# A change to a kernel

A Trainium2 kernel in raw Bass for eight cores. Each change is traced through the code before it is run; then its result is given, and at the end why.

## The inputs

From the reference program:

~~~python
kernel_name = 'mk_seq_postln_d1_jaxref_1024_f4214c'
def setup_inputs(seed: int = 0):
    np.random.seed(seed)
    _w = jnp.asarray
    def _L0_attn_setup():
        import jax, jax.numpy as jnp
        import numpy as np
        INV_SQRT2 = 0.7071067811865476
        def _haar_wavedec(x, level):
            details = []
            a = x
            for _ in range(level):
                e, o = (a[:, :, 0::2, :], a[:, :, 1::2, :])
                details.append((e - o) * INV_SQRT2)
                a = (e + o) * INV_SQRT2
            return [a] + details[::-1]
        def _haar_idwt_step(a, d):
            e = (a + d) * INV_SQRT2
            o = (a - d) * INV_SQRT2
            B, H, Lh, Dh = a.shape
            return jnp.stack([e, o], axis=3).reshape(B, H, 2 * Lh, Dh)
        key = jax.random.key(seed)
        ks = jax.random.split(key, 6)
        B, L, D, H, M = (8, 4096, 1024, 16, 3)
        Dh = D // H
        return {'query': jax.random.normal(ks[0], (B, L, D), jnp.float32), 'W_qkv': jax.random.normal(ks[1], (3 * D, D), jnp.float32) * 0.02, 'b_qkv': jnp.zeros((3 * D,), jnp.float32), 'W_out': jax.random.normal(ks[2], (D, D), jnp.float32) * 0.02, 'b_out': jnp.zeros((D,), jnp.float32), 'weight_q': jax.random.normal(ks[3], (H, M, Dh), jnp.float32), 'weight_v': jax.random.normal(ks[4], (H, M, Dh), jnp.float32)}
    _L0_attn_in = _L0_attn_setup()
    def _L0_ffn_setup():
        import jax, jax.numpy as jnp
        import numpy as np
        DIM = 1024
        HIDDEN = 3072
        SCALE = 1.0 / 127.0
        def _dequant(w_int, dtype):
            return w_int.astype(dtype) * jnp.asarray(SCALE, dtype)
        key = jax.random.key(seed)
        k_x, k_g, k_u, k_d = jax.random.split(key, 4)
        x = jax.random.normal(k_x, (4, 2048, DIM), dtype=jnp.float32)
        w_gate = jax.random.randint(k_g, (HIDDEN, DIM), -127, 128, dtype=jnp.int32)
        w_up = jax.random.randint(k_u, (HIDDEN, DIM), -127, 128, dtype=jnp.int32)
        w_down = jax.random.randint(k_d, (DIM, HIDDEN), -127, 128, dtype=jnp.int32)
        return {'x': x, 'w_gate': w_gate, 'w_up': w_up, 'w_down': w_down}
    _L0_ffn_in = _L0_ffn_setup()
    _d = {
        "L0_attn_query": _L0_attn_in["query"],
        "L0_attn_W_qkv": _L0_attn_in["W_qkv"],
        "L0_attn_b_qkv": _L0_attn_in["b_qkv"],
        "L0_attn_W_out": _L0_attn_in["W_out"],
        "L0_attn_b_out": _L0_attn_in["b_out"],
        "L0_attn_weight_q": _L0_attn_in["weight_q"],
        "L0_attn_weight_v": _L0_attn_in["weight_v"],
        "L0_ffn_w_gate": _L0_ffn_in["w_gate"],
        "L0_ffn_w_up": _L0_ffn_in["w_up"],
        "L0_ffn_w_down": _L0_ffn_in["w_down"],
    }
    _x0 = _d["L0_attn_query"]
    _d["L0_attn_query"] = jax.random.normal(jax.random.fold_in(jax.random.key(seed), 1), (2, 8192, 1024), dtype=_x0.dtype)
    del _x0
    return _d
~~~

## The kernel

This version passes the check below. Parts that the changes do not touch are left out, as marked.

~~~python
import numpy as np
import concourse.bass as bass
import concourse.mybir as mybir
from concourse.bass_utils import run_bass_kernel_spmd
F32 = mybir.dt.float32
BF16 = mybir.dt.bfloat16
I32 = mybir.dt.int32
I8 = mybir.dt.int8
U8 = mybir.dt.uint8
AF = mybir.ActivationFunctionType
ALU = mybir.AluOpType
NCORES = 8
D = 1024
TOK = 2048
NCH = 8
NG = 4
TG = 512
HCN = 24
NQ = 12
# ... lines 20 to 37 stand in the diff
GU_A = {"g": 6, "u": 2}
GU_B = {"g": 7, "u": 3}
GU_C = {"g": 4, "u": 0}
GU_D = {"g": 5, "u": 1}
HO = tuple(range(0, 11)) + tuple(range(12, 23)) + (11, 23)
def _gu_done(j, name):
# ... lines 44 to 58 stand in the diff
    _resv = nc.alloc_sbuf_tensor("resv", [128, AB], U8)
    BASE = nc.lookup_mloc(_resv).addr
    def at32(name, off, n):
        return nc.alloc_sbuf_tensor_at(name, [128, n], F32, offset=BASE + off).ap()
# ... lines 63 to 106 stand in the diff
              "M7": xblk(1, 0), "N6": xblk(0, 1)}
    w_at = {"M5": 0, "M3": 1, "Q4": 2, "N6": 3, "M7": 4, "N2": 5, "M1": 6}
    def part(j, i):
        o = D * ((1, 2, 0), (0, 1, 2))[j // NQ][i // 2] + TG * (i % 2)
        return yb[:, o:o + TG]
    def w_form(j, m, u):
        o = 1024 * w_at[m] + 512 * u
        return wslot[j % 2][:, o:o + 512]
# ... lines 115 to 136 stand in the diff
    s_ag = S("bn_aggr")
    s_rs = S("rstd")
    s_x1 = S("x1n")
    s_tr = S("x1_transposed")
    s_x1T = S("x1T")
# ... lines 142 to 144 left out
    s_wf = S("w_sum")
# ... lines 146 to 156 left out
    s_yn = S("y_norm")
# ... lines 158 to 179 stand in the diff
                e.dma_start(out=y_d[128 * t:128 * (t + 1), :], in_=ybt(NT + t)).then_inc(s_yst[(NT + t) % NY], 16)
            else:
                for n in range(2):
                    e.wait_ge(s_yn, t + 1 + n)
                    e.dma_start(out=y_d[128 * t:128 * (t + 1), TG * n:TG * (n + 1)],
                                in_=ybt(NT + t)[:, TG * n:TG * (n + 1)]).then_inc(s_yst[(NT + t) % NY], 16)
        for i in range(NY):
            n_st = len([t for t in range(NT) if (NT + t) % NY == i]) + (1 if (2 * NT - 1) % NY == i else 0)
# ... lines 188 to 209 stand in the diff
                e.wait_ge(s_gu, _gu_done(j - 2, "N6u"))
# ... lines 211 to 217 stand in the diff
            e.tensor_tensor(out=xblk(1, 0), in0=xblk(1, 0), in1=xblk(1, 1), op=ALU.add).then_inc(s_xp, 1)
# ... lines 219 to 249 stand in the diff
                x_sums(1)
            wgu_load(j)
# ... lines 252 to 296 stand in the diff
            o = pb[6 + t % 2].bitcast(BF16)
            for kk in range(8):
# ... lines 299 to 324 stand in the diff
                bank, opens = GU_A[u], True
            elif m == "N2":
                bank, opens = GU_B[u], True
            elif m == "M3":
                bank, opens = GU_A[u], False
            elif m == "Q4":
                bank, opens = GU_B[u], False
            elif m == "N6":
                bank, opens = GU_D[u], False
            else:
                bank, opens = GU_C[u], False
            w = w_form(j, m, 0 if u == "g" else 1)
            x = x_form[m]
            for kk in range(4):
                mm = e.matmul(pb[bank], w[:, 128 * kk:128 * (kk + 1)], x[:, kk, :],
                              start=(opens and kk == 0), stop=(kk == 3), skip_group_check=True)
            mm.then_inc(s_gu, 1)
        def quad(j):
# ... lines 343 to 351 stand in the diff
            e.wait_ge(s_wf, 3 * j + 2)
# ... lines 353 to 359 stand in the diff
            product(j, "M5u")
            if q == 0 and hh == 1:
# ... lines 362 to 365 left out
            if q == 0:
                e.wait_ge(s_xt, 2 * hh + 2)
            product(j, "M1g")
            product(j, "M3g")
            if q == 0:
                e.wait_ge(s_xp, 3 * hh + 1)
# ... lines 372 to 374 left out
            if q == 0:
                e.wait_ge(s_xp, 3 * hh + 2)
            e.wait_ge(s_z, 2 * j + 1)
            product(j, "M7g")
            if q == 0:
                e.wait_ge(s_xp, 3 * hh + 3)
# ... lines 381 to 386 left out
        for hh in range(2):
# ... lines 388 to 391 left out
            for tt in range(8):
                t = 8 * hh + tt
                for n in range(2):
                    if tt >= 3:
                        e.wait_ge(s_y2, 2 * (t - 3) + n + 1)
                    elif tt == 0 and n == 0:
                        e.wait_ge(s_silu, 4 * NQ * (hh + 1))
                    for i, hc in enumerate(HO):
                        if tt == 0 and n == 0:
                            if i == 0:
                                e.wait_ge(s_h, 4 * NQ * (hh + 1) - 4)
                            if i == HCN - 2:
                                e.wait_ge(s_h, 4 * NQ * (hh + 1))
                        mm = e.matmul(pb[_down_bank(t, n)],
                                      h[:, hc * 1024 + 128 * tt:hc * 1024 + 128 * (tt + 1)],
                                      wd[:, D * hc + TG * n:D * hc + TG * (n + 1)],
                                      start=(i == 0), stop=(i == HCN - 1))
                    mm.then_inc(s_dn, 1)
                if hh == 0 and tt < 4:
# ... lines 411 to 432 stand in the diff
                         bias=cons[:, 0:1], scale=1.0).then_inc(s_rs, 1)
            e.wait_ge(s_rs, 2 * L + 1)
            e.activation(out=rs[:, L % 2:L % 2 + 1], in_=rs[:, L % 2:L % 2 + 1], func=AF.Exp,
                         bias=0.0, scale=-0.5).then_inc(s_rs, 1)
        def x1T_evict(t):
            e.wait_ge(s_tr, t + 1)
# ... lines 439 to 452 stand in the diff
                e.wait_ge(s_w, 2 * j - 1 + i)
            e.activation(out=part(j, i), in_=pb[GU_A["gu"[i]]], func=AF.Copy, bias=0.0, scale=1.0).then_inc(s_p5, 1)
        def corner_copy(j, i):
# ... lines 456 to 462 stand in the diff
                e.wait_ge(s_fin, 4 * j - 3 + (1, 0, 3, 2)[i])
                if i >= 2:
                    e.wait_ge(s_h, 4 * j - 5 + i)
            e.activation(out=part(j, 2 + i), in_=pb[(GU_A, GU_B)[i % 2][u]], func=AF.Copy,
                         bias=0.0, scale=1.0).then_inc(s_cp, 1)
        def z_copy(j, i):
            u = "gu"[i]
            e.wait_ge(s_gu, _gu_done(j, "M1" + u))
# ... lines 471 to 477 stand in the diff
        def silu(j, i, bank):
            if j > 0:
                e.wait_ge(s_h, 4 * (j - 1) + i + 1)
            e.activation(out=sg[i], in_=pb[bank], func=AF.Silu, bias=0.0, scale=S_DEQ).then_inc(s_silu, 1)
        for hh in range(2):
            for q in range(NQ):
                j = NQ * hh + q
# ... lines 485 to 498 left out
            for tt in range(8):
                if hh == 0 and tt < 4:
                    x1T_evict(8 + 2 * tt)
# ... lines 502 to 579 stand in the diff
        def y_norm(t):
            normalise(NT + t, ybt(NT + t), 0, D, s_yn)
        def w_sum(j, i):
            w = wslot[j % 2].rearrange("p (s f) -> p s f", f=1024)
            if i == 0:
                e.wait_ge(s_wgu[j % 2], 32 * (j // 2 + 1))
                if j >= 2:
                    e.wait_ge(s_gu, _gu_done(j - 2, "N6u"))
                e.tensor_tensor(out=w[:, 4:6], in0=w[:, 0:4:3], in1=w[:, 2:3].to_broadcast([128, 2, 1024]),
                                op=ALU.add).then_inc(s_wf, 1)
            elif i == 1:
                e.wait_ge(s_wf, 3 * j + 1)
                e.tensor_tensor(out=w[:, 0:4:3], in0=w[:, 0:4:3], in1=w[:, 1:2].to_broadcast([128, 2, 1024]),
                                op=ALU.add).then_inc(s_wf, 1)
            else:
                e.tensor_tensor(out=w[:, 6], in0=w[:, 1], in1=w[:, 2], op=ALU.subtract).then_inc(s_wf, 1)
        def x_sum(hh, i):
            e.wait_ge(s_x1T, 8 * (hh + 1))
            if hh == 1:
                e.wait_ge(s_gu, _gu_done(NQ - 1, "N6u"))
            e.tensor_tensor(out=tx[i], in0=xblk(0, i), in1=xblk(1, 1),
                            op=ALU.subtract if i else ALU.add).then_inc(s_xt, 1)
        def w_pre(j, i):
# ... lines 603 to 609 left out
            e.tensor_tensor(out=pb[GU_C[u]], in0=pb[GU_B[u]], in1=part(j, i), op=ALU.subtract).then_inc(s_w, 1)
        def final(j, i):
# ... lines 612 to 614 left out
            bank = pb[(GU_C, GU_D)[i % 2][u]]
            e.tensor_tensor(out=bank, in0=bank, in1=part(j, 2 + 2 * (i // 2) + 1 - i % 2),
                            op=ALU.subtract).then_inc(s_fin, 1)
        def h_mult(j, i):
# ... lines 619 to 624 left out
            else:
                e.wait_ge(s_fin, 4 * j + i + 1)
# ... lines 627 to 648 stand in the diff
                w_pre(j, 0)
                if q > 0:
                    h_mult(j - 1, 3)
                elif hh == 0:
                    x1_norm(NT - 1)
# ... lines 654 to 656 left out
                if q < NQ - 1:
                    for i in range(3):
                        w_sum(j + 1, i)
                final(j, 0)
                final(j, 1)
                if q == 0 and hh == 1:
# ... lines 663 to 667 left out
                h_mult(j, 2)
# ... lines 669 to 677 stand in the diff
                    e.scalar_tensor_tensor(out=ybt(NT + t)[:, TG * n:TG * (n + 1)], in0=pb[_down_bank(t, n)],
                                           scalar=S_DEQ2, in1=x1n[:, D * t + TG * n:D * t + TG * (n + 1)],
                                           op0=ALU.mult, op1=ALU.add).then_inc(s_y2, 1)
                stats(NT + t, s_y2)
                if t == 7:
                    continue
                if t < NT - 1:
# ... lines 685 to 704 left out
def _host_pack(inputs):
    w_qkv = np.asarray(inputs["L0_attn_W_qkv"], dtype=np.float32)
    b_qkv = np.asarray(inputs["L0_attn_b_qkv"], dtype=np.float32)
    w_out = np.asarray(inputs["L0_attn_W_out"], dtype=np.float32)
    b_out = np.asarray(inputs["L0_attn_b_out"], dtype=np.float32)
    wq_w = np.asarray(inputs["L0_attn_weight_q"], dtype=np.float32)
    wv_w = np.asarray(inputs["L0_attn_weight_v"], dtype=np.float32)
# ... lines 712 to 716 left out
    wo = np.ascontiguousarray(w_out.T).reshape(NCH, 128, D)
    def _to_i8(a):
        assert a.dtype == np.int32 and a.dtype.byteorder in ("=", "<")
        return np.ascontiguousarray(a.view(np.int8)[..., 0::4])
    wg_p = _pack_lhsT(np.ascontiguousarray(w_gate.T), HCN)
    wu_p = _pack_lhsT(np.ascontiguousarray(w_up.T), HCN)
    gu = np.stack([wg_p, wu_p], axis=1).reshape(2, NQ, 2, 128, 2, 512)
    wgu = _to_i8(np.ascontiguousarray(np.stack(
        [gu[i, :, g, :, k] for i, k in ((0, 1), (0, 0), (1, 1), (1, 0)) for g in range(2)],
# ... lines 726 to 736 stand in the diff
def kernel(**inputs):
# ... lines 738 to 750 stand in the diff
~~~

## The check

Each version is built for the chip and then run in the instruction-level simulator with its race detector on. The run must end, and the outputs must be finite and agree with the reference within bounds. A version can fail by a data race, a semaphore race, a deadlock, NaN or inf, wrong values, a read of memory that it has not written, or a refusal by the build. The simulator fills memory that was never written with NaN and refuses most reads of bytes that still belong to an earlier tile.

## Change 1, to the kernel above

~~~diff
--- before.py
+++ after.py
@@ -20,18 +20,19 @@
 S_DEQ = 1.0 / 127.0
 S_DEQ2 = S_DEQ * S_DEQ
 EPS = 1e-5
-NMIX = 16
 NT = 16
-NXR = 12
 NY = 3
-LAG = 4
-def _halves(ap_, blk):
-    v = ap_.rearrange("p (b i) -> p b i", i=blk)
-    return v[:, :, 0:blk // 2], v[:, :, blk // 2:blk]
-def _blk(ap_, i):
-    return ap_.rearrange("p (b i) -> p b i", i=i)
+NINV = 6
+NB = 32
+C_L1 = 2.0 ** -1.5
+C_L2 = 2.0 ** -3.0
+C_L3 = 2.0 ** -4.5
+BLOCKS = ([(0, 0), (1, 0), (0, 1), (1, 1)] + [(c, u) for c in range(2, NCH) for u in (0, 1)]
+          + [(c, u) for c in range(NCH) for u in (2, 3)])
+def _tiles(ap_):
+    return ap_.rearrange("p (t i) -> p t i", i=128)
 def _wout_bank(t, n):
-    return 2 * t + n if t < 4 else 2 * (t % 3) + n
+    return (4 if t <= 6 else (4, 0, 2)[t % 3]) + n
 def _down_bank(t, n):
     return (4, 2, 0)[(t % 8) % 3] + n
 GU_ORDER = ("M5g", "N2g", "M5u", "N2u", "M1g", "M3g", "Q4g", "M1u", "M7g", "N6g", "M3u", "Q4u", "M7u", "N6u")
@@ -44,15 +45,14 @@
     return 14 * j + GU_ORDER.index(name) + 1
 def _build_nc():
     nc = bass.Bass("TRN2", target_bir_lowering=False)
-    x_d = nc.dram_tensor("x", [128, NCH * TOK], F32, kind="ExternalInput").ap()
     xn_d = nc.dram_tensor("xn", [TOK, D], F32, kind="ExternalInput").ap()
     wq_d = nc.dram_tensor("wq", [NCH, 128, 8 * 128], F32, kind="ExternalInput").ap()
     wv_d = nc.dram_tensor("wv", [NCH, 128, 8 * 128], F32, kind="ExternalInput").ap()
     wo_d = nc.dram_tensor("wo", [NCH, 128, D], F32, kind="ExternalInput").ap()
     wgu_d = nc.dram_tensor("wgu", [NQ, 128, 8 * 512], I8, kind="ExternalInput").ap()
     wd_d = nc.dram_tensor("wd", [128, HCN * D], I8, kind="ExternalInput").ap()
-    wfeat_d = nc.dram_tensor("wfeat", [D, 6], F32, kind="ExternalInput").ap()
-    biasp_d = nc.dram_tensor("biasp", [D, 2], F32, kind="ExternalInput").ap()
+    wfeat_d = nc.dram_tensor("wfeat", [128, NCH * 6], F32, kind="ExternalInput").ap()
+    biasp_d = nc.dram_tensor("biasp", [128, NCH * 2], F32, kind="ExternalInput").ap()
     bout_d = nc.dram_tensor("bout", [1, D], F32, kind="ExternalInput").ap()
     y_d = nc.dram_tensor("y", [TOK, D], F32, kind="ExternalOutput").ap()
     AB = 212800
@@ -63,44 +63,43 @@
     def at16(name, off, n):
         return nc.alloc_sbuf_tensor_at(name, [128, n], BF16, offset=BASE + off).ap()
     cons = at32("t_cons", 0, 16)
-    bias3 = at32("t_bias", 64, 16).rearrange("p (c k) -> p c k", k=2)
-    wf3 = at32("t_wfeat", 128, 48).rearrange("p (c k) -> p c k", k=6)
-    al3 = at32("t_alpha", 320, 32).rearrange("p (c k) -> p c k", k=4)
+    bias = at32("t_bias", 64, 16)
+    bias3 = bias.rearrange("p (c k) -> p c k", k=2)
+    wfeat = at32("t_wfeat", 128, 48)
+    wf3 = wfeat.rearrange("p (c k) -> p c k", k=6)
+    al3 = at32("t_alpha", 320, 24).rearrange("p (c k) -> p c k", k=3)
     ident = at16("t_ident", 448, 128)
     bst = at32("t_bst", 704, 2 * 12)
     mv = at32("t_mv", 832, 2 * 2)
     rs = at32("t_rs", 864, 2)
-    yb = at32("t_yb", 1024, NY * D)
-    o_X = 1024 + 4 * NY * D
-    X = at32("t_X", o_X, NCH * TOK)
-    xr = at32("t_xr", o_X, NXR * D)
-    h = at16("t_h", o_X, HCN * 1024)
-    o_mix = o_X + 65536
-    mix = at16("t_mix", o_mix, NCH * TOK)
-    wo = at16("t_wo", o_mix + 32768, NCH * D)
-    wd = at16("t_wd", o_mix, HCN * D)
-    o_xb = o_mix + 49152
-    xbf = at16("t_xbf", o_xb, NCH * TOK)
-    x1T = at16("t_x1T", o_xb, NCH * 1024).rearrange("p (k t) -> p k t", t=1024)
-    o_q = o_xb + 32768
-    qv = at16("t_qv", o_q, 2 * TOK)
-    s1 = at16("t_s1", o_q + 8192, 2048)
-    d1 = at16("t_d1", o_q + 12288, 2048)
-    s2 = at16("t_s2", o_q + 16384, 1024)
-    d2 = at16("t_d2", o_q + 18432, 1024)
-    s3 = at16("t_s3", o_q + 20480, 512)
-    d3 = at16("t_d3", o_q + 21504, 512)
-    slab = at16("t_slab", o_q + 22528, 4 * 1024)
-    x1n = at16("t_x1n", o_q, NT * D)
-    o_t = o_q + 32768
+    bq8 = at32("t_bq", 880, NCH)
+    bv8 = at32("t_bv", 912, NCH)
+    o_h = 1024
+    h = at16("t_h", o_h, HCN * 1024)
+    xr = at32("t_xr", o_h, NT * D)
+    wd = at16("t_wd", o_h + 49152, HCN * D)
+    mix = at16("t_mix", o_h + 65536, NCH * TOK)
+    o_x1T = o_h + 98304
+    x1T = at16("t_x1T", o_x1T, NCH * 1024).rearrange("p (k t) -> p k t", t=1024)
+    xbf = at16("t_xbf", o_x1T, 4 * D)
+    o_x1n = o_x1T + 16384
+    x1n = at16("t_x1n", o_x1n, NT * D)
+    xh = at16("t_xh", o_x1n, 2 * NCH * 1024).rearrange("p (s k t) -> p s k t", k=NCH, t=1024)
+    o_w = o_x1n + 32768
+    wslot = [at16("t_w0", o_w, 7168), at16("t_w1", o_w + 14336, 7168)]
+    slab = at16("t_slab", o_w, 16 * 1024)
+    o_t = o_w + 28672
     tx = [at16(f"t_tx{i}", o_t + 4096 * i, 2048).rearrange("p (k t) -> p k t", t=TG) for i in range(3)]
+    qb = at16("t_q", o_t + 4096, 4 * TG)
+    pr = at16("t_p", o_t + 8192, 2 * 1024)
     o_s = o_t + 12288
-    sg = [at32("t_sg0", o_s, TG), at32("t_sg1", o_s + 2048, TG),
-          at32("t_sg2", o_X + 49152 + 14336, TG), at32("t_sg3", o_xb + 16384 + 14336, TG)]
-    assert o_s + 4096 <= AB
-    wslot = [at16("t_w0", o_X + 49152, 7168), at16("t_w1", o_xb + 16384, 7168)]
-    qt = qv[:, 0:TOK]
-    vt = qv[:, TOK:2 * TOK]
+    sg = [at32(f"t_sg{i}", o_s + 2048 * i, TG) for i in range(4)]
+    a2 = at16("t_a2", o_s, 256).rearrange("p (t i) -> p t i", i=32)
+    a1 = at16("t_a1", o_s + 512, 512).rearrange("p (t i) -> p t i", i=64)
+    wo = at16("t_wo", o_s + 4096, NCH * D)
+    yb = at32("t_yb", o_s + 8192, NY * D)
+    haar = at16("t_haar", o_s + 20480, 128)
+    assert o_s + 20480 + 256 <= AB
     def xblk(kb, gi):
         return x1T[:, 4 * kb:4 * kb + 4, TG * gi:TG * (gi + 1)]
     x_form = {"M5": xblk(1, 1), "N2": xblk(0, 0), "M1": tx[0], "M3": tx[1], "Q4": tx[2],
@@ -115,22 +114,22 @@
     pb = [nc.alloc_psum_tensor(f"pb{i}", [128, 512], F32).ap() for i in range(8)]
     S = nc.alloc_semaphore
     s_memset = S("memset")
+    s_haar = S("haar_matrix")
     s_ident = S("ident")
-    s_isq = S("isq")
-    s_cons = S("cons")
     s_alpha = S("alpha")
     s_wfeat = S("wfeat_load")
     s_bias = S("bias_load")
-    s_x = [S(f"xload{c}") for c in range(NCH)]
-    s_castA = S("cast_act")
-    s_castV = S("cast_dve")
-    s_slab = [S(f"slab{i}") for i in range(4)]
+    s_x = [S(f"xload{t}") for t in range(NT)]
+    s_cast = S("x_cast")
+    s_hm = S("haar_mm")
+    s_hev = S("haar_evicted")
+    s_slab = [S(f"slab{i}") for i in range(16)]
     s_proj = S("proj")
-    s_ev = S("proj_evicted")
+    s_q = S("q_evicted")
+    s_pv = S("qv_product")
     s_mix = S("mix_step")
     s_wo = [S(f"woload{i}") for i in range(NCH)]
-    s_xr = [S(f"xres{i}") for i in range(NXR)]
-    s_xb = [S(f"xresbias{i}") for i in range(NXR)]
+    s_xb = [S(f"xresbias{t}") for t in range(NT)]
     s_wout = S("wout")
     s_y1 = S("y1")
     s_bn = S("bn_part")
@@ -158,22 +157,29 @@
     s_yst = [S(f"ystore{i}") for i in range(NY)]
     def ybt(t):
         return yb[:, D * (t % NY):D * (t % NY + 1)]
+    def xrt(t):
+        return xr[:, D * t:D * (t + 1)]
+    def xbft(t):
+        return xbf[:, D * (t % 4):D * (t % 4 + 1)]
+    def slabt(c, si):
+        return slab[:, 1024 * (2 * c + si):1024 * (2 * c + si + 1)]
+    def q_buf(b):
+        return _tiles(qb[:, TG * (b % 4):TG * (b % 4 + 1)])
+    def p_buf(c, half):
+        return _tiles(pr[:, 1024 * ((c + half) % 2):1024 * ((c + half) % 2 + 1)])
     def sync_prog(e):
-        e.dma_start(out=wf3, in_=wfeat_d.rearrange("(c p) k -> p c k", p=128)).then_inc(s_wfeat, 16)
-        e.dma_start(out=bias3, in_=biasp_d.rearrange("(c p) k -> p c k", p=128)).then_inc(s_bias, 16)
-        for c in range(4):
-            e.dma_start(out=X[:, c * TOK:(c + 1) * TOK],
-                        in_=x_d[:, c * TOK:(c + 1) * TOK]).then_inc(s_x[c], 16)
-        e.wait_ge(s_castA, 4)
-        e.wait_ge(s_castV, 4)
-        for t in range(NT):
-            if t < NXR:
-                if t % 2 == 0:
-                    e.wait_ge(s_proj, 8 * (t // 2 + 1))
-            else:
-                e.wait_ge(s_y1, 2 * (t - NXR) + 2)
-            e.dma_start(out=xr[:, D * (t % NXR):D * (t % NXR + 1)],
-                        in_=xn_d[128 * t:128 * (t + 1), :]).then_inc(s_xr[t % NXR], 16)
+        def x_load(t):
+            e.dma_start(out=xrt(t), in_=xn_d[128 * t:128 * (t + 1), :]).then_inc(s_x[t], 16)
+        for t in range(4):
+            x_load(t)
+        e.dma_start(out=wfeat, in_=wfeat_d).then_inc(s_wfeat, 16)
+        e.dma_start(out=bias, in_=biasp_d).then_inc(s_bias, 16)
+        for t in range(4, 8):
+            x_load(t)
+        for c in range(2, 6):
+            e.wait_ge(s_slab[2 * c + 1], 16)
+            x_load(2 * c + 4)
+            x_load(2 * c + 5)
         for t in range(NT):
             if t < NT - 1:
                 e.wait_ge(s_yn, t + 1)
@@ -188,22 +194,25 @@
             e.wait_ge(s_yst[i], 16 * n_st)
     def pool_prog(e):
         e.memset(cons[:, 0:1], EPS).then_inc(s_memset, 1)
-        e.memset(cons[:, 5:6], 0.5).then_inc(s_memset, 1)
-        def slab_load(i):
-            c, kind = i // 2, i % 2
-            if i >= 4:
-                e.wait_ge(s_proj, 8 * (c - 2) + 4 * kind + 4)
-            src = (wq_d, wv_d)[kind][c]
-            e.dma_start(out=slab[:, 1024 * (i % 4):1024 * (i % 4 + 1)], in_=src).then_inc(s_slab[i % 4], 16)
+        def slab_load(c):
+            e.dma_start(out=slabt(c, 0), in_=wq_d[c]).then_inc(s_slab[2 * c], 16)
+            e.dma_start(out=slabt(c, 1), in_=wv_d[c]).then_inc(s_slab[2 * c + 1], 16)
+        def haar_diag(n, cols, pattern, off, sign):
+            e.wait_ge(s_haar, n)
+            e.affine_select(out=cols, in_=cols, pattern=pattern, compare_op=ALU.not_equal, fill=sign,
+                            base=-off, channel_multiplier=1).then_inc(s_haar, 1)
         def wo_load(kk):
             e.dma_start(out=wo[:, D * kk:D * (kk + 1)], in_=wo_d[kk]).then_inc(s_wo[kk], 16)
         def bias_add(t):
-            e.wait_ge(s_xr[t % NXR], 16 * (t // NXR + 1))
-            e.dma_start(out=xr[:, D * (t % NXR):D * (t % NXR + 1)], in_=bout_d.to_broadcast([128, D]),
-                        accum_op=ALU.add).then_inc(s_xb[t % NXR], 16)
+            e.wait_ge(s_x[t], 16)
+            e.wait_ge(s_cast, t + 1)
+            e.dma_start(out=xrt(t), in_=bout_d.to_broadcast([128, D]),
+                        accum_op=ALU.add).then_inc(s_xb[t], 16)
         def wgu_load(j):
             w = wslot[j % 2]
-            if j >= 2:
+            if j < 2:
+                e.wait_ge(s_proj, (48, 60)[j])
+            else:
                 e.wait_ge(s_gu, _gu_done(j - 2, "Q4u"))
             e.dma_start(out=w[:, 0:3072], in_=wgu_d[j % NQ][:, 0:3072]).then_inc(s_wgu[j % 2], 16)
             if j >= 2:
@@ -211,7 +220,9 @@
             e.dma_start(out=w[:, 3072:4096], in_=wgu_d[j % NQ][:, 3072:4096]).then_inc(s_wgu[j % 2], 16)
         def x_sums(hh):
             e.wait_ge(s_x1T, 8 * (hh + 1))
-            if hh == 1:
+            if hh == 0:
+                e.wait_ge(s_mix, NINV * 16)
+            else:
                 e.wait_ge(s_gu, _gu_done(NQ - 1, "N6u"))
             e.tensor_tensor(out=tx[2], in0=xblk(1, 0), in1=xblk(0, 0), op=ALU.subtract).then_inc(s_xp, 1)
             e.wait_ge(s_xp, 3 * hh + 1)
@@ -219,31 +230,30 @@
             e.wait_ge(s_xt, 2 * hh + 2)
             e.tensor_tensor(out=xblk(0, 1), in0=xblk(0, 0), in1=xblk(0, 1), op=ALU.add).then_inc(s_xp, 1)
         slab_load(0)
-        slab_load(1)
-        for c in range(4, NCH):
-            e.dma_start(out=X[:, c * TOK:(c + 1) * TOK],
-                        in_=x_d[:, c * TOK:(c + 1) * TOK]).then_inc(s_x[c], 16)
-        slab_load(2)
-        slab_load(3)
+        e.memset(haar, 0.0).then_inc(s_haar, 1)
+        for k in range(2):
+            haar_diag(1 + k, haar[:, 64:128], [[-1, 64]], 64 * k, 1.0 - 2.0 * k)
+        for k in range(4):
+            haar_diag(3 + k, haar[:, 32:64], [[-1, 32]], 32 * k, 1.0 - 2.0 * (k % 2))
+        for k in range(4):
+            haar_diag(7 + k, haar[:, 0:32].rearrange("p (s g) -> p s g", g=16), [[0, 2], [-1, 16]], 32 * k, 1.0)
+        for k in range(4):
+            haar_diag(11 + 2 * k, haar[:, 0:16], [[-1, 16]], 32 * k + 16, 1.0)
+            haar_diag(12 + 2 * k, haar[:, 16:32], [[-1, 16]], 32 * k + 16, -1.0)
+        for c in range(1, NCH):
+            slab_load(c)
         e.memset(ident, 1.0).then_inc(s_ident, 1)
         e.wait_ge(s_ident, 1)
         e.affine_select(out=ident, in_=ident, pattern=[[-1, 128]], compare_op=ALU.is_equal, fill=0.0,
                         base=0, channel_multiplier=1).then_inc(s_ident, 1)
-        wo_load(0)
-        wo_load(1)
-        for c in range(2, NCH):
-            slab_load(2 * c)
-            slab_load(2 * c + 1)
-            wo_load(c)
-            bias_add(2 * (c - 2))
-            bias_add(2 * (c - 2) + 1)
-        e.wait_ge(s_castA, 4)
-        e.wait_ge(s_castV, 4)
+        for kk in range(NCH):
+            wo_load(kk)
+        for t in range(10):
+            bias_add(t)
         wgu_load(0)
-        e.wait_ge(s_proj, 64)
+        for t in range(10, NT):
+            bias_add(t)
         wgu_load(1)
-        for t in range(NXR, NT):
-            bias_add(t)
         x_sums(0)
         for j in range(2, 2 * NQ):
             if j == NQ + 2:
@@ -252,45 +262,73 @@
             if j < 6:
                 q = j - 2
                 e.wait_ge(s_wout, 2 * NT)
+                e.wait_ge(s_x1, NT)
                 e.dma_start(out=wd[:, 6 * D * q:6 * D * (q + 1)],
                             in_=wd_d[:, 6 * D * q:6 * D * (q + 1)]).then_inc(s_wd, 16)
     def tensor_prog(e):
-        for kk in range(8):
-            e.wait_ge(s_castV if kk % 2 else s_castA, kk // 2 + 1)
+        def haar_mm(t):
+            e.wait_ge(s_cast, t + 1)
+            for i in range(2):
+                k = 2 * t + i
+                if k >= 4:
+                    e.wait_ge(s_hev, k - 3)
+                for kk in range(4):
+                    f = 128 * (4 * i + kk)
+                    mm = e.matmul(pb[4 + k % 4][:, 128 * kk:128 * (kk + 1)], xbft(t)[:, f:f + 128], haar,
+                                  start=True, stop=True, skip_group_check=True)
+                mm.then_inc(s_hm, 1)
+        def proj(b):
+            c, u = BLOCKS[b]
+            e.wait_ge(s_hev, 8 * (u + 1))
             for si in range(2):
-                if kk == 0:
-                    e.wait_ge(s_slab[si], 16)
-                for g in range(NG):
-                    mm = e.matmul(pb[4 * si + g], slab[:, 1024 * si + 128 * kk:1024 * si + 128 * (kk + 1)],
-                                  xbf[:, kk * TOK + g * TG:kk * TOK + (g + 1) * TG],
+                e.wait_ge(s_slab[2 * c + si], 16)
+                if b >= 2:
+                    if si == 0:
+                        e.wait_ge(s_q, 4 * (b - 1))
+                    else:
+                        e.wait_ge(s_pv, 2 * (b - 1))
+                for kk in range(8):
+                    mm = e.matmul(pb[2 * (b % 2) + si], slabt(c, si)[:, 128 * kk:128 * (kk + 1)],
+                                  xh[:, u // 2, kk, TG * (u % 2):TG * (u % 2 + 1)],
                                   start=(kk == 0), stop=(kk == 7))
-                    if kk == 7:
-                        mm.then_inc(s_proj, 1)
-        for c in range(1, NCH):
-            for si in range(2):
-                i = 2 * c + si
-                e.wait_ge(s_slab[i % 4], 16 * (i // 4 + 1))
-                w = slab[:, 1024 * (i % 4):1024 * (i % 4 + 1)]
-                for g in range(NG):
-                    n = 8 * c + 4 * si + g
-                    e.wait_ge(s_ev, n - 7 if n < 12 else n - 3)
-                    for kk in range(8):
-                        mm = e.matmul(pb[n % 4], w[:, 128 * kk:128 * (kk + 1)],
-                                      xbf[:, kk * TOK + g * TG:kk * TOK + (g + 1) * TG],
-                                      start=(kk == 0), stop=(kk == 7))
-                    mm.then_inc(s_proj, 1)
+                mm.then_inc(s_proj, 1)
         def wout_mm(t, n, ks):
             for kk in ks:
                 mm = e.matmul(pb[_wout_bank(t, n)], mix[:, kk * TOK + 128 * t:kk * TOK + 128 * (t + 1)],
                               wo[:, D * kk + TG * n:D * kk + TG * (n + 1)],
-                              start=(kk == 0), stop=(kk == 7))
+                              start=(kk == 0), stop=(kk == 7), skip_group_check=True)
             return mm
+        def wout(t):
+            if t == 0:
+                e.wait_ge(s_mix, NINV * 8)
+                for kk in range(NCH):
+                    e.wait_ge(s_wo[kk], 16)
+            for n in range(2):
+                if t == 0:
+                    e.wait_ge(s_hev, 2 * NT)
+                elif t <= 6:
+                    e.wait_ge(s_y1, 2 * (t - 1) + n + 1)
+                elif t <= 8:
+                    e.wait_ge(s_q, 4 * (t + 24))
+                    e.wait_ge(s_pv, 2 * (t + 24))
+                else:
+                    e.wait_ge(s_y1, 2 * (t - 3) + n + 1)
+                if t == 8:
+                    e.wait_ge(s_mix, NINV * 15)
+                    wout_mm(t, n, range(7))
+                else:
+                    wout_mm(t, n, range(8)).then_inc(s_wout, 1)
+            if t == 8:
+                e.wait_ge(s_mix, NINV * 16)
+                for n in range(2):
+                    wout_mm(t, n, (7,)).then_inc(s_wout, 1)
         def transposes(t):
             e.wait_ge(s_x1, t + 1)
             if t >= 2:
                 e.wait_ge(s_x1T, t - 1)
             else:
-                e.wait_ge(s_y1, 7 + t)
+                e.wait_ge(s_hev, 2 * NT)
+                e.wait_ge(s_ident, 2)
             if t in (8, 9):
                 e.wait_ge(s_fin, 4 * NQ - 2)
                 e.wait_ge(s_silu, 4 * NQ)
@@ -299,26 +337,30 @@
                 mm = e.transpose(o[:, 128 * kk:128 * (kk + 1)], x1n[:, D * t + 128 * kk:D * t + 128 * (kk + 1)],
                                  ident)
             mm.then_inc(s_tr, 1)
-        e.wait_ge(s_mix, NMIX * 7)
-        for kk in range(7):
-            e.wait_ge(s_wo[kk], 16)
+        e.wait_ge(s_haar, 19)
         for t in range(4):
-            for n in range(2):
-                if 2 * t + n < 4:
-                    e.wait_ge(s_ev, 61 + 2 * t + n)
-                wout_mm(t, n, range(7))
-        e.wait_ge(s_mix, NMIX * 8)
-        e.wait_ge(s_wo[7], 16)
-        for t in range(4):
-            for n in range(2):
-                wout_mm(t, n, (7,)).then_inc(s_wout, 1)
-        e.wait_ge(s_ident, 2)
-        for t in range(4, NT):
-            for n in range(2):
-                e.wait_ge(s_y1, 2 * (t - 3) + n + 1)
-                wout_mm(t, n, range(8)).then_inc(s_wout, 1)
-            if t < 8 + LAG:
-                transposes(t - LAG)
+            haar_mm(t)
+        proj(0)
+        haar_mm(4)
+        haar_mm(5)
+        proj(1)
+        haar_mm(6)
+        haar_mm(7)
+        for b in range(2, 16):
+            proj(b)
+            if b in (5, 7, 9, 11):
+                haar_mm(b + 3)
+                haar_mm(b + 4)
+        for c in range(NCH):
+            proj(16 + 2 * c)
+            proj(17 + 2 * c)
+            wout(c)
+            if c >= 2:
+                transposes(c - 2)
+        for t in range(8, NT):
+            wout(t)
+            if t < 10:
+                transposes(t - 2)
         def product(j, name):
             m, u = name[0:2], name[2]
             if m == "M5":
@@ -343,9 +385,7 @@
             hh, q = j // NQ, j % NQ
             if q == 0:
                 e.wait_ge(s_x1T, 8 * (hh + 1))
-                if hh == 0:
-                    e.wait_ge(s_y1, 28)
-                else:
+                if hh == 1:
                     e.wait_ge(s_y2, 15)
             else:
                 e.wait_ge(s_silu, 4 * j)
@@ -353,7 +393,9 @@
             product(j, "M5g")
             product(j, "N2g")
             if q == 0:
-                if hh == 1:
+                if hh == 0:
+                    e.wait_ge(s_y1, 30)
+                else:
                     e.wait_ge(s_y2, 15)
             else:
                 e.wait_ge(s_cp, 4 * j)
@@ -411,22 +453,27 @@
                     transposes(8 + 2 * tt)
                     transposes(9 + 2 * tt)
     def scalar_prog(e):
-        e.wait_ge(s_memset, 2)
-        e.activation(out=cons[:, 5:6], in_=cons[:, 5:6], func=AF.Sqrt, bias=0.0, scale=1.0).then_inc(s_isq, 1)
-        for c in range(0, NCH, 2):
-            e.wait_ge(s_x[c], 16)
-            e.activation(out=xbf[:, c * TOK:(c + 1) * TOK], in_=X[:, c * TOK:(c + 1) * TOK],
-                         func=AF.Identity, bias=0.0, scale=1.0).then_inc(s_castA, 1)
-        e.wait_ge(s_bias, 16)
-        for n in range(64):
-            c, si, g = n // 8, (n // 4) % 2, n % 4
-            e.wait_ge(s_proj, n + 1)
-            if c >= 1 and g == 0 and si == 0:
-                e.wait_ge(s_mix, NMIX * (c - 1) + 2)
-            dst = qt if si == 0 else vt
-            bank = n if n < 8 else n % 4
-            e.activation(out=dst[:, g * TG:(g + 1) * TG], in_=pb[bank], func=AF.Identity,
-                         bias=bias3[:, c, si:si + 1], scale=1.0).then_inc(s_ev, 1)
+        def haar_evict(t):
+            for i in range(2):
+                k = 2 * t + i
+                e.wait_ge(s_hm, k + 1)
+                e.activation(out=xh[:, t // 8, 4 * i:4 * i + 4, 128 * (t % 8):128 * (t % 8 + 1)],
+                             in_=_tiles(pb[4 + k % 4]), func=AF.Copy, bias=0.0, scale=1.0).then_inc(s_hev, 1)
+        def q_evict(b):
+            c = BLOCKS[b][0]
+            e.wait_ge(s_proj, 2 * b + 1)
+            if b >= 4:
+                e.wait_ge(s_pv, 2 * (b - 3))
+            src = _tiles(pb[2 * (b % 2)])
+            dst = q_buf(b)
+            e.activation(out=dst[:, :, 0:16], in_=src[:, :, 0:16], func=AF.Identity,
+                         bias=bq8[:, c:c + 1], scale=al3[:, c, 0:1]).then_inc(s_q, 1)
+            e.activation(out=dst[:, :, 16:32], in_=src[:, :, 16:32], func=AF.Copy,
+                         bias=0.0, scale=al3[:, c, 1:2]).then_inc(s_q, 1)
+            e.activation(out=dst[:, :, 32:64], in_=src[:, :, 32:64], func=AF.Copy,
+                         bias=0.0, scale=al3[:, c, 2:3]).then_inc(s_q, 1)
+            e.activation(out=dst[:, :, 64:128], in_=src[:, :, 64:128], func=AF.Copy,
+                         bias=0.0, scale=C_L1).then_inc(s_q, 1)
         def rstd(L):
             e.wait_ge(s_ag, L + 1)
             e.activation(out=rs[:, L % 2:L % 2 + 1], in_=mv[:, 2 * (L % 2) + 1:2 * (L % 2) + 2], func=AF.Ln,
@@ -439,14 +486,35 @@
             e.activation(out=x1T[:, :, 128 * (t % 8):128 * (t % 8 + 1)],
                          in_=pb[6 + t % 2].bitcast(BF16).rearrange("p (k t) -> p k t", t=128),
                          func=AF.Copy, bias=0.0, scale=1.0).then_inc(s_x1T, 1)
-        for t in range(NT):
-            if LAG <= t < 8 + LAG:
-                x1T_evict(t - LAG)
+        for t in range(4):
+            haar_evict(t)
+        e.wait_ge(s_alpha, 5)
+        q_evict(0)
+        haar_evict(4)
+        haar_evict(5)
+        q_evict(1)
+        haar_evict(6)
+        haar_evict(7)
+        for b in range(2, 16):
+            q_evict(b)
+            if b in (5, 7, 9, 11):
+                haar_evict(b + 3)
+                haar_evict(b + 4)
+        e.wait_ge(s_memset, 1)
+        for c in range(NCH):
+            q_evict(16 + 2 * c)
+            q_evict(17 + 2 * c)
+            rstd(c)
+            if c >= 2:
+                x1T_evict(c - 2)
+        for t in range(8, NT):
+            if t < 10:
+                x1T_evict(t - 2)
             rstd(t)
         def m5_copy(j, i):
             e.wait_ge(s_gu, _gu_done(j, "M5" + "gu"[i]))
             if j == 0:
-                e.wait_ge(s_x1, 14)
+                e.wait_ge(s_wout, 2 * NT)
             elif j == NQ:
                 e.wait_ge(s_yst[0], 32)
             else:
@@ -456,7 +524,7 @@
             u = "gu"[i // 2]
             e.wait_ge(s_gu, _gu_done(j, ("M3", "Q4")[i % 2] + u))
             if j == 0:
-                e.wait_ge(s_x1, 15 + i // 2)
+                e.wait_ge(s_wout, 2 * NT)
             elif j == NQ:
                 e.wait_ge(s_yst[1 + i // 2], 48)
             else:
@@ -471,7 +539,7 @@
             if i == 1 and j > 0:
                 e.wait_ge(s_h, 4 * j)
             if j == 0:
-                e.wait_ge(s_y1, 30 + 2 * i)
+                e.wait_ge(s_y1, 32 - 4 * i)
             elif j == NQ:
                 e.wait_ge(s_y2, 16)
             e.activation(out=pb[GU_D[u]], in_=pb[GU_C[u]], func=AF.Copy, bias=0.0, scale=-1.0).then_inc(s_z, 1)
@@ -502,78 +570,61 @@
                     x1T_evict(9 + 2 * tt)
                 rstd(NT + 8 * hh + tt)
     def vector_prog(e):
-        e.wait_ge(s_isq, 1)
-        e.tensor_tensor(out=cons[:, 2:3], in0=cons[:, 5:6], in1=cons[:, 5:6], op=ALU.mult).then_inc(s_cons, 1)
-        e.wait_ge(s_cons, 1)
-        e.tensor_tensor(out=cons[:, 2:3], in0=cons[:, 2:3], in1=cons[:, 5:6], op=ALU.mult).then_inc(s_cons, 1)
-        e.wait_ge(s_cons, 2)
-        e.tensor_tensor(out=cons[:, 4:5], in0=cons[:, 2:3], in1=cons[:, 2:3], op=ALU.mult).then_inc(s_cons, 1)
-        e.wait_ge(s_cons, 3)
-        e.tensor_tensor(out=cons[:, 3:4], in0=cons[:, 4:5], in1=cons[:, 2:3], op=ALU.mult).then_inc(s_cons, 1)
-        e.wait_ge(s_cons, 4)
-        e.wait_ge(s_wfeat, 16)
-        for j, scol in ((0, 3), (1, 3), (2, 4)):
-            e.scalar_tensor_tensor(out=al3[:, :, j], in0=wf3[:, :, j], scalar=cons[:, scol:scol + 1],
-                                   in1=wf3[:, :, 3 + j], op0=ALU.mult, op1=ALU.mult).then_inc(s_alpha, 1)
-        for c in range(1, NCH, 2):
-            e.wait_ge(s_x[c], 16)
-            e.tensor_copy(xbf[:, c * TOK:(c + 1) * TOK], X[:, c * TOK:(c + 1) * TOK]).then_inc(s_castV, 1)
-        d1q, d1v = d1[:, 0:1024], d1[:, 1024:2048]
-        d2q, d2v = d2[:, 0:512], d2[:, 512:1024]
-        s3q, s3v = s3[:, 0:256], s3[:, 256:512]
-        d3q, d3v = d3[:, 0:256], d3[:, 256:512]
-        a2 = s2[:, 512:1024]
-        a1 = s1[:, 0:1024]
-        e.wait_ge(s_alpha, 3)
-        for c in range(NCH):
-            b = NMIX * c
-            e.wait_ge(s_ev, 8 * (c + 1))
-            if c > 0:
-                e.wait_ge(s_mix, b)
-            ev, od = _halves(qv, 8)
-            e.tensor_tensor(out=_blk(s1, 4), in0=ev, in1=od, op=ALU.add).then_inc(s_mix, 1)
-            e.tensor_tensor(out=_blk(d1, 4), in0=ev, in1=od, op=ALU.subtract).then_inc(s_mix, 1)
-            e.wait_ge(s_mix, b + 2)
-            e.scalar_tensor_tensor(out=d1q, in0=d1q, scalar=cons[:, 2:3], in1=d1v,
-                                   op0=ALU.mult, op1=ALU.mult).then_inc(s_mix, 1)
-            ev, od = _halves(s1, 4)
-            e.tensor_tensor(out=_blk(s2, 2), in0=ev, in1=od, op=ALU.add).then_inc(s_mix, 1)
-            e.tensor_tensor(out=_blk(d2, 2), in0=ev, in1=od, op=ALU.subtract).then_inc(s_mix, 1)
-            e.wait_ge(s_mix, b + 5)
-            e.scalar_tensor_tensor(out=d2q, in0=d2q, scalar=al3[:, c, 2:3], in1=d2v,
-                                   op0=ALU.mult, op1=ALU.mult).then_inc(s_mix, 1)
-            ev, od = _halves(s2, 2)
-            e.tensor_tensor(out=_blk(s3, 1), in0=ev, in1=od, op=ALU.add).then_inc(s_mix, 1)
-            e.tensor_tensor(out=_blk(d3, 1), in0=ev, in1=od, op=ALU.subtract).then_inc(s_mix, 1)
-            e.wait_ge(s_mix, b + 7)
-            e.scalar_tensor_tensor(out=s3q, in0=s3q, scalar=al3[:, c, 0:1], in1=s3v,
-                                   op0=ALU.mult, op1=ALU.mult).then_inc(s_mix, 1)
-            e.wait_ge(s_mix, b + 8)
-            e.scalar_tensor_tensor(out=d3q, in0=d3q, scalar=al3[:, c, 1:2], in1=d3v,
-                                   op0=ALU.mult, op1=ALU.mult).then_inc(s_mix, 1)
-            ev, od = _halves(a2, 2)
-            e.wait_ge(s_mix, b + 10)
-            e.tensor_tensor(out=ev, in0=_blk(s3q, 1), in1=_blk(d3q, 1), op=ALU.add).then_inc(s_mix, 1)
-            e.tensor_tensor(out=od, in0=_blk(s3q, 1), in1=_blk(d3q, 1), op=ALU.subtract).then_inc(s_mix, 1)
-            ev, od = _halves(a1, 4)
-            e.wait_ge(s_mix, b + 12)
-            e.tensor_tensor(out=ev, in0=_blk(a2, 2), in1=_blk(d2q, 2), op=ALU.add).then_inc(s_mix, 1)
-            e.tensor_tensor(out=od, in0=_blk(a2, 2), in1=_blk(d2q, 2), op=ALU.subtract).then_inc(s_mix, 1)
-            ev, od = _halves(mix[:, c * TOK:(c + 1) * TOK], 8)
-            e.wait_ge(s_mix, b + 14)
-            e.tensor_tensor(out=ev, in0=_blk(a1, 4), in1=_blk(d1q, 4), op=ALU.add).then_inc(s_mix, 1)
-            e.tensor_tensor(out=od, in0=_blk(a1, 4), in1=_blk(d1q, 4), op=ALU.subtract).then_inc(s_mix, 1)
+        def cast(t):
+            e.wait_ge(s_x[t], 16)
+            if t >= 4:
+                e.wait_ge(s_hm, 2 * (t - 3))
+            e.tensor_copy(xbft(t), xrt(t)).then_inc(s_cast, 1)
+        def alphas():
+            e.wait_ge(s_wfeat, 16)
+            for j, cst in ((0, C_L3), (1, C_L3), (2, C_L2)):
+                e.scalar_tensor_tensor(out=al3[:, :, j], in0=wf3[:, :, j], scalar=cst,
+                                       in1=wf3[:, :, 3 + j], op0=ALU.mult, op1=ALU.mult).then_inc(s_alpha, 1)
+            e.wait_ge(s_bias, 16)
+            e.tensor_scalar(out=bv8, in0=bias3[:, :, 1], scalar1=8.0, scalar2=None,
+                            op0=ALU.mult).then_inc(s_alpha, 1)
+            e.wait_ge(s_alpha, 4)
+            e.scalar_tensor_tensor(out=bq8, in0=bias3[:, :, 0], scalar=8.0, in1=al3[:, :, 0],
+                                   op0=ALU.mult, op1=ALU.mult).then_inc(s_alpha, 1)
+        def qv_product(b):
+            c, u = BLOCKS[b]
+            e.wait_ge(s_q, 4 * (b + 1))
+            e.wait_ge(s_proj, 2 * b + 2)
+            dst = p_buf(c, u // 2)[:, 4 * (u % 2):4 * (u % 2) + 4, :]
+            vsrc = _tiles(pb[2 * (b % 2) + 1])
+            qsrc = q_buf(b)
+            e.scalar_tensor_tensor(out=dst[:, :, 0:16], in0=vsrc[:, :, 0:16], scalar=bv8[:, c:c + 1],
+                                   in1=qsrc[:, :, 0:16], op0=ALU.add, op1=ALU.mult).then_inc(s_pv, 1)
+            e.tensor_tensor(out=dst[:, :, 16:128], in0=vsrc[:, :, 16:128], in1=qsrc[:, :, 16:128],
+                            op=ALU.mult).then_inc(s_pv, 1)
+        def inverse(c, half):
+            p = p_buf(c, half)
+            n = NINV * (8 * half + c)
+            e.wait_ge(s_pv, 2 * (BLOCKS.index((c, 2 * half + 1)) + 1))
+            e.tensor_tensor(out=a2[:, :, 0:16], in0=p[:, :, 0:16], in1=p[:, :, 16:32],
+                            op=ALU.add).then_inc(s_mix, 1)
+            e.tensor_tensor(out=a2[:, :, 16:32], in0=p[:, :, 0:16], in1=p[:, :, 16:32],
+                            op=ALU.subtract).then_inc(s_mix, 1)
+            e.wait_ge(s_mix, n + 2)
+            e.tensor_tensor(out=a1[:, :, 0:32], in0=a2, in1=p[:, :, 32:64], op=ALU.add).then_inc(s_mix, 1)
+            e.tensor_tensor(out=a1[:, :, 32:64], in0=a2, in1=p[:, :, 32:64], op=ALU.subtract).then_inc(s_mix, 1)
+            m = _tiles(mix[:, c * TOK + 1024 * half:c * TOK + 1024 * (half + 1)])
+            e.wait_ge(s_mix, n + 4)
+            e.tensor_tensor(out=m[:, :, 0:64], in0=a1, in1=p[:, :, 64:128], op=ALU.add).then_inc(s_mix, 1)
+            e.tensor_tensor(out=m[:, :, 64:128], in0=a1, in1=p[:, :, 64:128], op=ALU.subtract).then_inc(s_mix, 1)
+        def yt(L):
+            return xrt(L) if L < NT else ybt(L)
         def stats(L, done):
             st = bst[:, 12 * (L % 2):12 * (L % 2 + 1)]
             for n in range(2):
                 e.wait_ge(done, 2 * (L % NT) + n + 1)
-                e.bn_stats(out=st[:, 6 * n:6 * (n + 1)], in_=ybt(L)[:, TG * n:TG * (n + 1)]).then_inc(s_bn, 1)
+                e.bn_stats(out=st[:, 6 * n:6 * (n + 1)], in_=yt(L)[:, TG * n:TG * (n + 1)]).then_inc(s_bn, 1)
             e.wait_ge(s_bn, 2 * L + 2)
             e.bn_aggr(out=mv[:, 2 * (L % 2):2 * (L % 2 + 1)], in_=st).then_inc(s_ag, 1)
         def normalise(L, dst, lo, hi, done):
             if lo == 0:
                 e.wait_ge(s_rs, 2 * L + 2)
-            e.tensor_scalar(out=dst, in0=ybt(L)[:, lo:hi], scalar1=mv[:, 2 * (L % 2):2 * (L % 2) + 1],
+            e.tensor_scalar(out=dst, in0=yt(L)[:, lo:hi], scalar1=mv[:, 2 * (L % 2):2 * (L % 2) + 1],
                             scalar2=rs[:, L % 2:L % 2 + 1], op0=ALU.subtract, op1=ALU.mult).then_inc(done, 1)
         def x1_norm(t):
             normalise(t, x1n[:, D * t:D * (t + 1)], 0, D, s_x1)
@@ -627,22 +678,47 @@
                 up = pb[(GU_C, GU_D)[i - 2]["u"]]
             e.tensor_tensor(out=h[:, hc * 1024 + gi * TG:hc * 1024 + (gi + 1) * TG],
                             in0=up, in1=sg[i], op=ALU.mult).then_inc(s_h, 1)
-        for t in range(NT):
-            e.wait_ge(s_xb[t % NXR], 16 * (t // NXR + 1))
-            if t >= NY:
-                e.wait_ge(s_x1, t - NY + 1)
+        def y1_add(t):
+            e.wait_ge(s_xb[t], 16)
             for n in range(2):
                 e.wait_ge(s_wout, 2 * t + n + 1)
-                e.tensor_tensor(out=ybt(t)[:, TG * n:TG * (n + 1)], in0=pb[_wout_bank(t, n)],
-                                in1=xr[:, D * (t % NXR) + TG * n:D * (t % NXR) + TG * (n + 1)],
-                                op=ALU.add).then_inc(s_y1, 1)
-            if t > 0:
-                x1_norm(t - 1)
+                e.tensor_tensor(out=xrt(t)[:, TG * n:TG * (n + 1)], in0=pb[_wout_bank(t, n)],
+                                in1=xrt(t)[:, TG * n:TG * (n + 1)], op=ALU.add).then_inc(s_y1, 1)
+        for t in range(4):
+            cast(t)
+        alphas()
+        cast(4)
+        cast(5)
+        qv_product(0)
+        cast(6)
+        cast(7)
+        qv_product(1)
+        qv_product(2)
+        inverse(0, 0)
+        qv_product(3)
+        inverse(1, 0)
+        for c in range(2, NCH):
+            for i in range(2):
+                if c < 6:
+                    cast(2 * c + 4 + i)
+                qv_product(2 * c + i)
+            inverse(c, 0)
+        for c in range(NCH):
+            qv_product(16 + 2 * c)
+            if c > 0:
+                x1_norm(c - 1)
+            qv_product(17 + 2 * c)
+            inverse(c, 1)
+            y1_add(c)
+            stats(c, s_y1)
+            if 4 <= c < 7:
+                w_sum(0, c - 4)
+        for t in range(8, NT):
+            y1_add(t)
+            x1_norm(t - 1)
             stats(t, s_y1)
-            if 4 <= t < 7:
-                w_sum(0, t - 4)
-            if t in (12, 13):
-                x_sum(0, t - 12)
+            if t in (13, 14):
+                x_sum(0, t - 13)
         for hh in range(2):
             for q in range(NQ):
                 j = NQ * hh + q
@@ -669,9 +745,7 @@
             h_mult(NQ * hh + NQ - 1, 3)
             for tt in range(8):
                 t = 8 * hh + tt
-                if t < NY:
-                    e.wait_ge(s_x1, NT)
-                else:
+                if t >= NY:
                     e.wait_ge(s_yst[(NT + t) % NY], 16 * (t // NY))
                 for n in range(2):
                     e.wait_ge(s_dn, 2 * t + n + 1)
@@ -726,11 +800,11 @@
         axis=2)).reshape(NQ, 128, 8 * 512))
     wd = _to_i8(np.ascontiguousarray(
         w_down.T.reshape(HCN, 128, D).transpose(1, 0, 2)).reshape(128, HCN * D))
-    wfeat = np.ascontiguousarray(np.concatenate(
-        [wq_w.transpose(0, 2, 1).reshape(D, 3), wv_w.transpose(0, 2, 1).reshape(D, 3)],
-        axis=1))
-    biasp = np.ascontiguousarray(np.stack(
-        [b_qkv[0:1024], b_qkv[2048:3072]], axis=1))
+    def _per_partition(a):
+        return np.ascontiguousarray(a.reshape(NCH, 128, -1).transpose(1, 0, 2)).reshape(128, -1)
+    wfeat = _per_partition(np.concatenate(
+        [wq_w.transpose(0, 2, 1).reshape(D, 3), wv_w.transpose(0, 2, 1).reshape(D, 3)], axis=1))
+    biasp = _per_partition(np.stack([b_qkv[0:1024], b_qkv[2048:3072]], axis=1))
     bout = np.ascontiguousarray(b_out.reshape(1, D))
     return {"wq": wq, "wv": wv, "wo": wo, "wgu": wgu, "wd": wd,
             "wfeat": wfeat, "biasp": biasp, "bout": bout}
@@ -738,13 +812,10 @@
     x = np.asarray(inputs["L0_attn_query"], dtype=np.float32)
     common = _host_pack(inputs)
     _BREV = [0, 4, 2, 6, 1, 5, 3, 7]
-    xt = x.reshape(16384 // 8, 8, D)[:, _BREV, :].reshape(16384, D)
-    shards = [np.ascontiguousarray(
-        xt[i * TOK:(i + 1) * TOK].T.reshape(NCH, 128, TOK)
-        .transpose(1, 0, 2).reshape(128, NCH * TOK)) for i in range(NCORES)]
+    xt = x.reshape(16384 // 128, 16, 8, D)[:, :, _BREV, :].transpose(0, 2, 1, 3).reshape(16384, D)
     nc = _build_nc()
-    in_maps = [dict(common, x=shards[i], xn=np.ascontiguousarray(xt[i * TOK:(i + 1) * TOK])) for i in range(NCORES)]
+    in_maps = [dict(common, xn=np.ascontiguousarray(xt[i * TOK:(i + 1) * TOK])) for i in range(NCORES)]
     res = run_bass_kernel_spmd(nc, in_maps, core_ids=list(range(NCORES)))
     out = np.concatenate([np.asarray(res.results[i]["y"]) for i in range(NCORES)], axis=0)
-    out = out.reshape(16384 // 8, 8, D)[:, _BREV, :]
+    out = out.reshape(16384 // 128, 8, 16, D).transpose(0, 2, 1, 3)[:, :, _BREV, :]
     return np.ascontiguousarray(out.reshape(2, 8192, D).astype(np.float32))
~~~

### Trace

1. The diff, in order.
- Constants: `NMIX`, `NXR`, `LAG` go; `NINV = 6`, `BLOCKS` (32 pairs) and a new `_wout_bank` arrive.
- DRAM: `x` goes; `wfeat` and `biasp` become partition-major.
- SBUF: new overlays of `xr`, `wd`, `mix`, `xbf`, `xh`, `slab`, `qb`, `pr`, `a1`, `a2`, `sg`, `wo`, `yb`, `haar`.
- Semaphores: `s_haar`, `s_cast`, `s_hm`, `s_hev`, `s_q`, `s_pv`, 16 `s_slab`, 16 `s_x`, 16 `s_xb`.
- Sync: 16 row loads. Pool: Haar matrix, slabs, `bias_add`, `wgu_load` gates.
- PE: `haar_mm`, `proj`, `wout`, and the `transposes` schedule.
- ACT: `haar_evict`, `q_evict`, `x1T_evict`. DVE: `cast`, `alphas`, `qv_product`, `inverse`, in-place `y1_add`.
- Host: rows permuted within 128-token tiles.

2. Space, as offsets from BASE: `h` 1024..50176; `xr` 1024..66560; `wd` 50176..99328; `mix` 66560..99328; `x1T` 99328..115712 (`xbf` in its first 8192); `x1n`/`xh` ..148480; `wslot` ..177152; `slab` 148480..181248; `qb` 181248..185344; `pr` ..189440; `sg` 189440..197632; `wo` 193536..209920; `yb` 197632..209920; `haar` ..210176. This is within `AB` = 212800, which is unchanged. The small tables end at 944, below 1024.

3. Haar matrix. Memset gives 1. The diagonals wait for 1, 2, then 3..6, 7..10 and 11..18, ending at 19; PE waits `s_haar, 19`. Columns 64:128 hold +1 at p=j and -1 at j+64. Columns 32:64 carry signs + - + -. The last eight calls add the ±1 rows at 32k+16. The host puts token brev[r] of group g at 16r+g, so rows j and j+64 hold tokens 0 and 1 of a pair. Output undoes this with the involution `_BREV`. The values agree.

4. Scaling. Three factors of 2^-1.5 give 2^-4.5 for levels s3 and d3, 2^-3 for d2 and 2^-1.5 for d1. The bias enters only the sum of eight tokens, hence `8.0` in `bq8` and `bv8`. `alphas` raises `s_alpha` to 5, which ACT awaits. `inverse` writes s3±d3, a2±d2, a1±d1 into the matching halves.

5. `cast`/`haar_mm`/`haar_evict`. `cast(4)` waits `s_hm` 2, the two halves of tile 0, for `xbf` slot 0. `haar_mm(15)` has k=30 and 31 and waits `s_hev` 27 and 28, the previous users of those banks. Four `start=True` matmuls share a bank on disjoint columns, each complete alone; the PSUM page says only bits are cleared, so the data stays. `proj` for u waits `s_hev` 8(u+1), tiles 0 to 4u+3. Closed.

6. `proj` banks. b=2 waits `s_q` 4 and `s_pv` 2, the readers of b=0. b=31 waits 120 and 60, the readers of b=29. `q_buf` slot b%4 waits `s_pv` 2(b-3), which is b-4. Closed.

7. Slab reuse. Each slab is 2048 bytes: w0 covers slabs 0..6 (c=0..3, Q only for c=3), w1 covers 7..13. c=3 last runs as b=23, count 48; c=6 as b=29, count 60. The gates are `(48, 60)[j]`. `tx[0]` covers slabs 14 and 15; `x_sum(0, 0)` waits `s_x1T` 8, after all projections on PE. `tx[2]` covers `pr`; Pool waits `s_mix` 96.

8. Output projection. Tiles 0..6 use banks 4,5; tile 0 waits `s_hev` 32 and tiles 1..6 wait for `s_y1` of the tile before. t=7 uses 0,1 after `s_q` 124 and `s_pv` 62, which is b=30. t=8 uses 2,3 after b=31. t=9 returns to 4 after y1 of tile 6. Tile 8 takes kk 0..6 at `s_mix` 90 and kk 7 at 96. Banks 6,7 carry only transposes by then.

9. Could the order deadlock? `w_sum(0, 0)` on DVE at c=4 needs `wgu_load(0)`, which needs projection 48 (b=23) and `bias_add(9)`, hence `cast(9)` from c=2. Both precede. `bias_add(15)` needs `cast(15)`, at c=5. `cast(12)` needs `haar_mm(8)`, after `proj(5)`, which needs `s_pv` 8. `transposes(c-2)` need `x1_norm(c-2)`, done at DVE iteration c-1. No cycle.

10. Entry to the feed-forward. Tile 13 is in banks 0,1, tile 14 in 2,3, tile 15 in 4,5. M5u waits `s_y1` 30 (through tile 14). `z_copy` waits 32 for bank 5 and 28 for bank 1. `part` overlays `wo`, and both copies wait `s_wout` 32. `wd` covers `mix` and `xr` tiles 12..15; Pool waits `s_wout` 32 and `s_x1` 16. `x1n` tile 8 falls on `xh` half 1, written after all projections.

11. DVE's own scratch. `inverse` waits `n + 2` and `n + 4`, so the previous `a2` reads are known complete before `a2` is rewritten, and the previous `a1` reads before `a1` is. What of `pr`? `p_buf` picks `(c + half) % 2`. In half 0, c=2 reuses slot 0, last read by `inverse(0, 0)`; `inverse(1, 0)` in between waits `s_mix` 10, so those reads are complete.

12. The seam between halves: `inverse(7, 0)` uses (7+0)%2 = 1. Next on DVE is `qv_product(16)`, block (0, 2), half 1: (0+1)%2 = 1, the same slot. The last two instructions of `inverse(7, 0)` read `p[:, :, 64:128]` of all eight tiles and bring `s_mix` to 48. The second instruction of `qv_product(16)` writes `dst[:, :, 16:128]` of tiles 0..3: overlapping bytes.

13. Which wait orders them? `qv_product(16)` waits `s_q` 68 and `s_proj` 34. ACT's q 16 waits `s_proj` 33 and `s_pv` 26; PE's block 16 waits `s_pv` 30, `s_q` 60 and `s_hev` 24. All are at or before `qv_product(14)`. The first wait for `s_mix` 48 outside DVE is in `wout(0)`, issued after these projections. So no semaphore covers the two last reads.

14. Does queue order cover it? The Trainium skill's VectorE page describes a drain that is a start-to-start gap, not a visibility fence, and lets an instruction that is not held start earlier; it measures stale read-after-write cases, and does not say that a write after a read is ordered. This kernel waits on its own engine for just this hazard: `w_sum` with i=1 waits `s_wf, 3 * j + 1` before overwriting slots 0 and 3 that i=0 only read, and the removed mixer waited `s_mix, b` before rewriting `s1`. The seam has no such wait.

15. Remaining reuse: `mv` is rewritten by `bn_aggr` after a wait on `s_bn`, whose increments follow the earlier `x1_norm` on that queue. `bst` follows `s_rs`. `xr` in place follows `s_xb`, itself after `s_cast`. These close.

16. Forecast. Values, space, PSUM banks and progress all close. The one open place is `pr` slot 1 at the seam, a write after a read on one engine with no semaphore between. If the detector demands a wait there, it reports a data race at `qv_product(16)`. If it takes in-order DVE execution as enough, the kernel passes. The first is somewhat more likely.

Verdict before the run: it fails with a data race (chance of passing: 45 in 100).

### Result

The version was refused by the build.

~~~text
AssertionError: SBUF tensor t_bq_51 offset=17392 not aligned to 32
  line 816, in kernel: nc = _build_nc()
  line 75, in _build_nc: bq8 = at32("t_bq", 880, NCH)
  line 62, in at32: return nc.alloc_sbuf_tensor_at(name, [128, n], F32, offset=BASE + off).ap()
~~~

## Trying a fix

The message says that the build refuses `t_bq`, created by `bq8 = at32("t_bq", 880, NCH)`, because its address 17392 is no multiple of 32. The helper passes `BASE + off`, so `BASE` is 17392 - 880 = 16512, which is 516 times 32. The fault therefore lies in the table's own offset: 880 is 27.5 times 32. The change added this line and `t_bv` at 912, which is 28.5 times 32 and would be refused next. The repair must supply two offsets that are multiples of 32, with 32 bytes each, clear of the other tables. `rs` ends at 872 and `o_h` is 1024, so 896 and 928 fit, ending at 960. Moving `BASE` would misalign every other table. The other printed offsets of placed tensors are multiples of 32. Step 2 checked space, not alignment.

~~~diff
--- before.py
+++ after.py
@@ -73,6 +73,6 @@
     mv = at32("t_mv", 832, 2 * 2)
     rs = at32("t_rs", 864, 2)
-    bq8 = at32("t_bq", 880, NCH)
-    bv8 = at32("t_bv", 912, NCH)
+    bq8 = at32("t_bq", 896, NCH)
+    bv8 = at32("t_bv", 928, NCH)
     o_h = 1024
     h = at16("t_h", o_h, HCN * 1024)
~~~

Addresses 17408 and 17440 are multiples of 32, and the tables occupy 896 to 928 and 928 to 960, disjoint from each other, `rs` and `h`, so the refusal should go. No count and no total changes. The build stopped before anything ran, so the open seam at `qv_product(16)` is still untested: a race detector that wants a wait between the last reads of `pr` slot 1 and its rewriting would report it. That is the main risk. Chance of passing: 60 in 100.

The patched version failed with a data race.

~~~text
RaceCondition: Single-core race (core 0)
WRITE(t_p_68) without proper synchronization with prior op READ(t_p_68) which is DVE instruction #101, but this WRITE is only synchronized with DVE instructions through #99.
Prior Instruction I-5234 : DVE TensorTensor out=[dt.bfloat16@t_mix_56_set+14400:[[16384, 128], [128, 8], [1, 64]]] in=[dt.bfloat16@t_a1_74_set:[[512, 128], [1, 512]], dt.bfloat16@t_p_68_set+1088:[[2048, 128], [128, 8], [1, 64]]] op=AluOpType.subtract  update:S[mix_step]++1
Current Instruction I-5238 : DVE TensorTensor out=[dt.bfloat16@t_p_68_set+1040:[[2048, 128], [128, 4], [1, 112]]] in=[dt.float32@pb1_set+16:[[512, 128], [128, 4], [1, 112]], dt.bfloat16@t_q_67_set+16:[[2048, 128], [128, 4], [1, 112]]] op=AluOpType.mult  update:S[qv_product]++1
~~~

### A second try, on top of the first

The first cause was right: the alignment refusal is gone and a fault that it hid now shows, the seam of steps 12 to 14. The prior instruction, DVE #101, is the last of `inverse(7, 0)`: mix offset 14400 is 7 * 2048 + 64, and `t_p` offset 1088 is slot 1 plus 64. The current write, at 1040, is slot 1 plus 16, the `tensor_tensor` of `qv_product(16)`. The last `s_mix` wait there, `n + 4` = 46, covers only through #99. In the change, `(c + half) % 2` gives slot 1 to both (7, half 0) and (0, half 1), with no inverse between them. The repair can wait for `s_mix` 48, `NINV * 8`, before `qv_product(16)`. Elsewhere the inverse between two uses of a slot waits past the earlier reads. Doing it once before the loop leaves every buffer and count alone.

~~~diff
--- before.py
+++ after.py
@@ -704,4 +704,5 @@
                 qv_product(2 * c + i)
             inverse(c, 0)
+        e.wait_ge(s_mix, NINV * 8)
         for c in range(NCH):
             qv_product(16 + 2 * c)
~~~

Eight half-0 inverses each add 6, so `s_mix` reaches 48 from DVE instructions already queued before this wait; it cannot deadlock. Both reads, #100 and #101, are then complete before slot 1 is rewritten. Only DVE raises `s_mix`, and its later increments come after the wait. The remaining risk is another fault beyond this point, in the second half or the feed-forward entry with its left-out lines. The printed reuses of `pr`, `a1`, `a2`, `mv` and `bst` there recount as covered. Chance of passing: 77 in 100.

The patched version passed the check.

The run confirms that the two edits together pass the check; the first try's hunk alone did not pass, the second's was not run alone, and the patched version was not run on a chip. The patch cures both faults. The added wait reaches a little further than the race: it also holds the first write of `qv_product(16)`, columns 0:16, which the two outstanding reads do not touch. The wait could stand between that function's two instructions. The printed lines show no further place to mend.

## Why change 1 failed

The alignment rule comes from the message and is stricter than the Trainium skill's SBUF page, which asks only that an operand start at a multiple of its element size, 4 bytes here. Before the change the small tables all started on multiples of 32, the last of them `rs` at 864.

The second rule comes from the race report: between compute instructions of one engine such as VectorE, a write must wait until earlier reads of the same bytes are known complete, and the engine's queue order does not count as that proof. Before the change `e.wait_ge(s_mix, b)` for `c > 0` protected the mixer's scratch at each new `c`. In the new code an inverse between two uses of a `pr` slot supplied such a wait by its own steps, except at the seam between the halves.

On a chip. The build refuses this version, so no program exists and nothing reaches a chip.

The trace in hindsight. Step 2 went wrong. It closed the layout with "The small tables end at 944, below 1024", checking overlap and the upper limit but no start address. That any 4-byte-aligned gap would serve was assumed. The printed offsets hinted otherwise: every small table kept from the passing kernel starts on a multiple of 32, even `rs` after `mv`, which fills only 16 bytes from 832. Step 16 repeats the slip when it says that space closes and that `pr` slot 1 is the one open place; its forecast of a data race was therefore not what stopped this version.

Steps 12 to 14 hold: they named the second fault, and the first try's run reported it once the refusal was gone. The patched version adds the missing wait there and passed. Step 16 left open whether the detector takes in-order DVE execution as enough; it does not.

To carry over. When a change adds tensors at hand-chosen SBUF offsets, check each new start against the allocator's 32-byte alignment, and not only for overlap and total size; the offsets of the kept tables show the pattern. A refusal by the build also leaves every suspected race untested: where a buffer rotation crosses a seam between loops, recount which wait covers the last reads.
